# A change to a kernel

A Trainium2 kernel in raw Bass. Each change is traced through the code before it is run; then its result is given, and at the end why.

## The inputs

From the reference program:

~~~python
kernel_name = 'mk_decoder_preln_d1_seqx_r8_a776a7'
~~~

The reference program's inputs, by name, type and shape:

~~~text
x: float32 [32, 128, 128]
ctx_1024: float32 [32, 128, 128]
L0_attn_gamma: float32 [128]
L0_attn_beta: float32 [128]
L0_attn_W_qkv: float32 [384, 128]
L0_attn_W_out: float32 [128, 128]
L0_ffn_w_gate: float32 [512, 128]
L0_ffn_w_up: float32 [512, 128]
L0_ffn_w_down: float32 [128, 512]
~~~

## The kernel

This version passes the check below. Parts that the changes do not touch are left out, as marked.

~~~python
import struct
from contextlib import ExitStack
import concourse.bass as bass
from concourse import mybir
F32 = mybir.dt.float32
BF16 = mybir.dt.bfloat16
ALU = mybir.AluOpType
ACT = mybir.ActivationFunctionType
AX = mybir.AxisListType
B, S, D = 32, 128, 128
H = 16
HD = D // H
FF = 512
FC = FF // 128
# ... lines 15 to 18 left out
ROUND = 1.5 * 2.0**23
T = 2
NG = B // T
NT = T * S
HPC = 4
CH = H // HPC
CPG = T * CH
# ... lines 26 to 29 left out
RING = 4
SLOT_K = [(0, 3), (3, 2), (5, 1)]
# ... lines 32 to 69 stand in the diff
    if step in ("s2", "c2"):
# ... lines 71 to 87 stand in the diff
TABLE, PER_BODY = ordinals()
class Group:
    def __init__(self, v, ref):
        self.v, self.ref, self.b = v, ref, ref % 2
    def nth(self, bank, key, i):
        return (self.v - self.ref) * PER_BODY[bank] + TABLE[bank, key, i, self.ref]
def wait(eng, sem, value):
    if not isinstance(value, int) or value > 0:
# ... lines 96 to 105 stand in the diff
        n = pair * 2 + LOOP_FROM
        body(n, LOOP_FROM)
        body(n + 1, LOOP_FROM + 1)
    for n in range(LOOP_TO, LAST + 1):
        body(n, n)
def build(nc, x, ctx_k, ctx_t, gamma, beta, w_qk, w_v, w_o, w_gate, w_up, w_down, out):
    with ExitStack() as stack:
        def sb(name, shape, dt=F32):
            return stack.enter_context(nc.sbuf_tensor(name, shape, dt))
        def sem(name):
            return stack.enter_context(nc.semaphore(name))
        bank = {n: stack.enter_context(nc.psum_tensor(f"bank_{n}", [128, 512], F32))
                for n in ("p10", "p11", "p20", "p21", "pv", "a", "b", "c")}
        filled = {n: sem(f"filled_{n}") for n in bank if n != "pv"}
        taken = {n: sem(f"taken_{n}") for n in bank}
        ring_used = sem("ring_used")
        ident = sb("ident", [128, 128])
        ident_b = sb("ident_b", [128, 128], BF16)
        mask_qk = sb("mask_qk", [128, 128], BF16)
# ... lines 125 to 130 stand in the diff
        wv = sb("wv", [128, 128])
        wo = sb("wo", [128, 128])
        wraw = sb("wraw", [128, 3, FF])
# ... lines 134 to 140 left out
        x_in = sb("x_in", [128, 2, T, D])
        s_bn = sb("s_bn", [128, 2, T, 6])
        s_mv = sb("s_mv", [128, 2, T, 2])
        s_small = sb("s_small", [128, 2, 8, T])
        y = sb("y", [128, 2, T, D])
        z = sb("z", [128, 2, T, D])
        base = sb("base", [128, 2, T, D])
# ... lines 148 to 156 left out
        s_oT = sb("s_oT", [128, T, 512])
        s_rs = sb("s_rs", [128, T, H])
        s_o = sb("s_o", [128, T, D])
        s_onT = sb("s_onT", [128, T, S])
        x1 = sb("x1", [128, 2, T, D])
        x1c = sb("x1c", [128, 2, T, D])
        c_bn = sb("c_bn", [128, 2, T, 6])
        c_mv = sb("c_mv", [128, 2, T, 2])
        c_small = sb("c_small", [128, 2, 3, T])
# ... lines 166 to 175 left out
        c_oT = sb("c_oT", [128, T, 512])
# ... lines 177 to 180 left out
        f_mv = sb("f_mv", [128, 2, T, 2])
        f_small = sb("f_small", [128, 2, 12, T])
# ... lines 183 to 187 left out
        xqT = sb("xqT", [128, 2, NT], BF16)
# ... lines 189 to 191 left out
        hr = sb("hr", [128, T, FF])
        hq = sb("hq", [128, T, FF], BF16)
        hT = sb("hT", [128, T, FC, 128], BF16)
# ... lines 195 to 201 left out
        pool_set = sem("pool_set")
        stacks_set = sem("stacks_set")
        weights = sem("weights")
        weight_sums = sem("weight_sums")
        x_loaded = sem("x_loaded")
# ... lines 207 to 212 stand in the diff
        s_maxed = sem("s_maxed")
        s_mspilled = sem("s_mspilled")
        s_mrow = sem("s_mrow")
        s_norm = sem("s_norm")
        c_loaded = sem("c_loaded")
# ... lines 218 to 223 stand in the diff
        c_stacked = sem("c_stacked")
        c_mspilled = sem("c_mspilled")
        c_mrow = sem("c_mrow")
        c_norm = sem("c_norm")
        f_stats = sem("f_stats")
        f_scales = sem("f_scales")
        f_maxed = sem("f_maxed")
        f_square = sem("f_square")
        f_hidden = sem("f_hidden")
        f_quant = sem("f_quant")
        written = sem("written")
# ... lines 235 to 241 stand in the diff
                eng.wait_ge(pool_set, 1)
            wait(eng, sem_, value)
        x_v = x.rearrange("(g t) s d -> g s t d", t=T)
        out_v = out.rearrange("(g t) s d -> g s t d", t=T)
# ... lines 246 to 253 stand in the diff
        def _(sp):
            for dst, src in ((wqk[:], w_qk), (wv[:], w_v), (wo[:], w_o), (wraw[:, 0, :], w_gate),
                             (wraw[:, 1, :], w_up), (wraw[:, 2, :], w_down), (gam[:], gamma), (bet[:], beta)):
                sp.dma_start(dst, src).then_inc(consts_in, 16)
            def load_stacks(g, spill, q_stack, k_stack, sem_):
# ... lines 259 to 261 left out
                for slot, part in SLOT_Q:
                    sp.dma_start(q_rows[slot * HD:(slot + 1) * HD, g.b, :],
                                 parts[g.b, 0, part * HD:(part + 1) * HD, :]).then_inc(sem_, 16)
                for slot, n in SLOT_K:
# ... lines 266 to 275 stand in the diff
                             s_parts[:, g.b].rearrange("p s c n -> p (s c) n")).then_inc(s_spilled, 16)
                wait_alone(sp, s_spilled, 16 * (g.v + 1))
                if g.ref >= 2:
                    before = Group(g.v - 2, g.ref - 2)
# ... lines 280 to 292 stand in the diff
                sp.dma_start(c_spill[g.b].rearrange("s c p n -> p (s c) n"),
                             c_parts[:, g.b].rearrange("p s c n -> p (s c) n")).then_inc(c_spilled, 16)
                wait_alone(sp, c_spilled, 16 * (g.v + 1))
                if g.ref >= 2:
                    before = Group(g.v - 2, g.ref - 2)
                    wait_alone(sp, filled["p20"], before.nth("p20", "c2", CPG - 2) + 1)
                    wait_alone(sp, filled["p21"], before.nth("p21", "c2", CPG - 1) + 1)
                load_stacks(g, c_spill, c_q, c_k, c_stacked)
            def max_rows(a, mspill, mspilled, key):
                q_stack, row = attn[a][0], attn[a][4]
                def step(g, t):
                    wait_alone(sp, taken["b"], g.nth("b", key, t) + 1)
                    wait_alone(sp, mrow[a], 16 * (T * g.v + t - 2 * T + 1))
                    sp.dma_start(mspill[g.b, :, t, :], row[:, g.b, t, :]).then_inc(mspilled, 16)
                    wait_alone(sp, mspilled, 16 * (T * g.v + t + 1))
# ... lines 308 to 320 stand in the diff
        @block.gpsimd
        def _(pool):
            nc.gpsimd.memset(ident[:], 0.0).then_inc(pool_set, 1)
            nc.gpsimd.memset(ident_b[:], 0.0).then_inc(pool_set, 1)
            nc.gpsimd.memset(mask_qk[:], 0.0).then_inc(pool_set, 1)
# ... lines 326 to 349 stand in the diff
                nc.gpsimd.tensor_scalar(small[:, g.b, 0, :], var, 1.0, EPS, ALU.mult, ALU.add).then_inc(sem_, 1)
                nc.gpsimd.tensor_scalar(small[:, g.b, 2, :], mean, -1.0, 0.0, ALU.mult, ALU.add).then_inc(sem_, 1)
                wait_alone(pool, sem_, n * g.v + 1)
# ... lines 353 to 365 stand in the diff
                nc.gpsimd.tensor_tensor(sm[:, 4, :], sm[:, 3, :], s_mv[:, g.b, :, 1], ALU.mult).then_inc(s_scales, 1)
                wait_alone(pool, s_scales, at + 5)
                nc.gpsimd.tensor_scalar(sm[:, 5, :], sm[:, 4, :], 1.0, EPS, ALU.mult, ALU.add).then_inc(s_scales, 1)
# ... lines 369 to 373 left out
                for t in range(T):
                    nc.gpsimd.tensor_scalar(z[:, g.b, t, :], x_in[:, g.b, t, :], scalar(s_small, g, 2, t),
                                            scalar(s_small, g, 7, t), ALU.add, ALU.mult).then_inc(s_scales, 1)
# ... lines 377 to 390 stand in the diff
                cat = g.v * N_CCTX
                wait_alone(pool, c_ctx, cat)
# ... lines 393 to 399 left out
                nc.gpsimd.tensor_tensor(parts[:, 2, :], rest, parts[:, 1, :], ALU.subtract).then_inc(c_ctx, 1)
                for t in range(T):
# ... lines 402 to 422 stand in the diff
                                            ALU.add, ALU.mult).then_inc(f_scales, 1)
                wait_alone(pool, f_maxed, N_FMAX * g.v + 1)
                nc.gpsimd.tensor_tensor(sm[:, 3, :], sm[:, 1, :], f_max[:, g.b], ALU.mult).then_inc(f_scales, 1)
# ... lines 426 to 443 left out
                wait_alone(pool, f_scales, at + 11 + 2 * T)
                nc.gpsimd.tensor_scalar(sm[:, 10, :], sm[:, 9, :], wc[:, 0:1], 0.0, ALU.mult, ALU.add)\
                    .then_inc(f_scales, 1)
# ... lines 447 to 478 stand in the diff
            def exps(key):
                def step(g, i):
                    name = f"p2{i % 2}"
                    act.wait_ge(filled[name], g.nth(name, key, i) + 1)
                    nth = g.nth("ring", key, i)
                    wait(act, ring_used, nth - RING + 1)
                    slot = (CPG * (0 if key == "c2" else 1) + i) % RING
                    nc.scalar.activation(ring[:, slot, :], bank[name][:], ACT.Exp, scale=SCALE)\
                        .then_inc(taken[name], 1)
                return step
            def take_pv(key, step2, oT, okey):
                def step(g, i):
# ... lines 491 to 493 left out
                    act.wait_ge(ring_used, g.nth("ring", step2, i) + 1)
                    if g.ref >= 1:
# ... lines 496 to 514 stand in the diff
            def free(name, g, key, i):
                wait(pe, taken[name], g.nth(name, key, i))
            def first_scores(a, key):
                q, k = attn[a][0], attn[a][1]
                def step(g, i):
# ... lines 520 to 524 left out
                    if a == "s":
                        mm(bank[name][:].rearrange("p (j k) -> p j k", j=HPC), ident_b[:],
                           mask_qk[:].unsqueeze(1).to_broadcast([128, HPC, S]), start=True, stop=False,
                           skip_group_check=True)
                    for j in range(HPC):
                        last = mm(bank[name][:, j * S:(j + 1) * S], q[0:DATA_ROWS, g.b, c * HPC + j, tok],
                                  k[0:DATA_ROWS, g.b, c * HPC + j, tok], start=(a == "c"), stop=True,
                                  skip_group_check=True)
                    last.then_inc(filled[name], 1)
                return step
            def max_turn(a, key):
                neg = attn[a][3]
                def step(g, t):
                    free("b", g, key, t)
                    for p in range(2):
                        name = f"p1{p}"
                        pe.wait_ge(taken[name], g.nth(name, a + "1", t * CH + CH - 2 + p) + 1)
                    tr(bank["b"][0:H, 0:S // 2].bitcast(BF16), neg[:, g.b, t, :], ident_b[:])\
                        .then_inc(filled["b"], 1)
                return step
            def second_scores(a, key):
                q, k = attn[a][0], attn[a][1]
                def step(g, i):
# ... lines 548 to 552 left out
                    if a == "s":
                        mm(bank[name][:].rearrange("p (j k) -> p j k", j=HPC), ident_b[:],
                           mask_kq[:].unsqueeze(1).to_broadcast([128, HPC, S]), start=True, stop=False,
                           skip_group_check=True)
                    for j in range(HPC):
                        last = mm(bank[name][:, j * S:(j + 1) * S], k[0:ROWS, g.b, c * HPC + j, tok],
                                  q[0:ROWS, g.b, c * HPC + j, tok], start=(a == "c"), stop=True,
                                  skip_group_check=True)
                    last.then_inc(filled[name], 1)
                return step
            def products(a, key):
                v = attn[a][2]
                key2 = a + "2"
                def step(g, i):
# ... lines 567 to 582 left out
            def turn_o(g, t, key, step, oT):
                free("b", g, key, t)
                pe.wait_ge(taken["pv"], g.nth("pv", step, t * CH) + 1)
# ... lines 586 to 641 stand in the diff
                    last = mm(bank["c"][:, 0:D], hT[:, t, c, :], wq[:, 2, c * D:(c + 1) * D],
                              start=(c == 0), stop=(c == FC - 1))
                last.then_inc(filled["c"], 1)
            pe.wait_ge(weights, 1)
            pe.wait_ge(pool_set, POOL_SET)
# ... lines 647 to 658 stand in the diff
            for st, value in ((s_q, 0.0), (s_k, ONE_PAIR)):
                V.memset(st[32:ROWS].rearrange("p b h n -> p (b h n)").bitcast(F32), value).then_inc(stacks_set, 1)
# ... lines 661 to 683 left out
            def stats(src, bn, mv, sem_, n, g):
                for t in range(T):
                    V.bn_stats(bn[:, g.b, t, :], src[:, g.b, t, :]).then_inc(sem_, 1)
# ... lines 687 to 697 stand in the diff
                rest, parts = s_rest[:, g.b], s_parts[:, g.b]
                V.tensor_tensor(rest, bank["a"][:].rearrange("p (s n) -> p s n", s=2), parts[:, :, 0, :], ALU.subtract).then_inc(taken["a"], 1)
                dve.wait_ge(taken["a"], g.nth("a", "qk", 0) + 1)
                V.tensor_copy(parts[:, :, 1, :], rest).then_inc(s_lo, 1)
                dve.wait_ge(s_lo, N_SLO * g.v + 1)
                V.tensor_tensor(parts[:, :, 2, :], rest, parts[:, :, 1, :], ALU.subtract).then_inc(s_lo, 1)
            def maxima(a, key):
                neg = attn[a][3]
                def step(g, i):
                    name, t, c = f"p1{i % 2}", i // CH, i % CH
                    dve.wait_ge(filled[name], g.nth(name, key, i) + 1)
                    if g.ref >= 2 and c == 0:
                        dve.wait_ge(filled["b"], Group(g.v - 2, g.ref - 2).nth("b", a + "mT", t) + 1)
                    V.tensor_reduce(neg[:, g.b, t, c * HPC:(c + 1) * HPC],
                                    bank[name][:].rearrange("p (j k) -> p j k", j=HPC), AX.X, ALU.max,
                                    negate=True).then_inc(taken[name], 1)
                return step
            def max_take(a, key, mspilled):
                row = attn[a][4]
                def step(g, t):
# ... lines 718 to 722 left out
            def normalise(g, t, key, rs, o, sem_, per):
                heads = bank["b"][:].rearrange("p (h c) -> p h c", c=32)
                dve.wait_ge(filled["b"], g.nth("b", key, t) + 1)
                wait(dve, sem_, per * (T * g.v + t))
                V.reciprocal(rs[:, t, :], heads[:, :, HD]).then_inc(sem_, 1)
# ... lines 728 to 747 stand in the diff
                V.tensor_tensor(rest, bank["a"][:, 0:NT], parts[:, 0, :], ALU.subtract).then_inc(taken["a"], 1)
                dve.wait_ge(taken["a"], g.nth("a", "qT", 0) + 1)
                V.tensor_copy(parts[:, 1, :], rest).then_inc(c_lo, 1)
                dve.wait_ge(c_lo, N_CLO * g.v + 1)
                V.tensor_tensor(parts[:, 2, :], rest, parts[:, 1, :], ALU.subtract).then_inc(c_lo, 1)
            def cout(g, t):
                at = 2 * (T * g.v + t)
                normalise(g, t, "cOT", c_rs, c_o, c_norm, 2).then_inc(taken["b"], 1)
                dve.wait_ge(taken["b"], g.nth("b", "cOT", t) + 1)
# ... lines 757 to 782 stand in the diff
                V.tensor_tensor(hid[:, t, :], relu2[:, t, :], bank["c"][:], ALU.mult).then_inc(f_hidden, 1)
# ... lines 784 to 790 stand in the diff
                dve.wait_ge(f_hidden, at + 2)
                V.reciprocal(sm[:, 2:3], sm[:, 1:2]).then_inc(f_hidden, 1)
                dve.wait_ge(f_hidden, at + 3)
                V.tensor_scalar(sm[:, 3:4], sm[:, 2:3], f_small[:, g.b, 11, t:t + 1], None, ALU.mult)\
                    .then_inc(f_hidden, 1)
                V.tensor_scalar(sm[:, 4:5], sm[:, 1:2], wc[:, 1:2], None, ALU.mult).then_inc(f_hidden, 1)
# ... lines 797 to 817 stand in the diff
    import concourse.bacc as bacc
    from concourse.bass_utils import run_bass_kernel_spmd
# ... lines 820 to 844 left out
~~~

## The check

Each version is built for the chip and then run in the instruction-level simulator with its race detector on. The run must end, and the outputs must be finite and agree with the reference within bounds. A version can fail by a data race, a semaphore race, a deadlock, NaN or inf, wrong values, a read of memory that it has not written, or a refusal by the build. The simulator fills memory that was never written with NaN and refuses most reads of bytes that still belong to an earlier tile.

## Change 1, to the kernel above

~~~diff
--- before.py
+++ after.py
@@ -32,38 +32,44 @@
 SLOT_Q = [(0, 0), (1, 0), (2, 0), (3, 1), (4, 1), (5, 2)]
 ONE_PAIR = struct.unpack("f", struct.pack("I", 0x3F803F80))[0]
 LOADS = len(SLOT_K) + len(SLOT_Q)
-LAG = {"xload": -1, "snorm": -1, "sproj": -1, "ssplit": -1, "s1": 0, "smax": 0, "s2": 0, "spv": 0, "sout": 0,
-       "xnorm": 1, "xproj": 1, "c1": 2, "cmax": 2, "c2": 3, "cpv": 3, "cout": 3,
-       "fnorm": 3, "fturn": 3, "fup": 4, "fhid": 4, "fdown": 4}
-def lag(step, i):
-    return LAG[step] + (step == "sout" and i == T - 1)
+FIRST_HALF = {
+    0: ([("zT", 0, -1)], [("cmT", 1, 3), ("sP", 0, 1), ("sbase", 0, 0), ("cmax", 1, 3)]),
+    1: ([("sOT", 1, 1), ("sadd", 0, 1)], [("qk", 0, -1), ("snorm", 1, 1)]),
+    2: ([("sOn", 1, 1), ("v", 0, -1)], [("split", 0, -1), ("xqT", 0, 4)]),
+    3: ([("sP", 1, 1)], [("gu", 0, 4), ("sadd", 1, 1)]),
+    4: ([("smT", 0, 0), ("xstats", 0, 1)], [("fmul", 0, 4), ("smax", 0, 0), ("xload", 0, -2)]),
+    5: ([("gu", 1, 4)], [("hq", 0, 4)]),
+    6: ([("cOT", 0, 3), ("fmul", 1, 4)], [("hT", 0, 4), ("cout", 0, 3)]),
+    7: ([("dn", 0, 4)], [("hq", 1, 4)])}
+SECOND_HALF = {
+    0: ([("y", 0, 4), ("hT", 1, 4)], [("smT", 1, 0), ("smax", 1, 0)]),
+    1: ([("dn", 1, 4), ("xctx", 0, 1)], [("qT", 0, 1)]),
+    2: ([("y", 1, 4), ("cOT", 1, 3)], [("cout", 1, 3), ("xsplit", 0, 1)]),
+    3: ([("fstats", 0, 3)], [("xkeep", 0, 1)]),
+    4: ([("cmT", 0, 2)], [("sstats", 0, -2), ("cmax", 0, 2)]),
+    5: ([("fmax", 0, 3)], []),
+    6: ([("sOT", 0, 0)], [("snorm", 0, 0)]),
+    7: ([("sOn", 0, 0), ("finv", 0, 3)], [])}
 def order():
-    steps = [("xload", 0)]
-    for i in range(CPG):
-        steps.append(("s1", i))
-        steps.append(("c2", i))
-        if i:
-            steps.append(("cpv", i - 1))
-        steps += {0: [("fup", 0)], 1: [("sout", T - 1)], 2: [("fhid", 0), ("fup", 1)],
-                  3: [("fdown", 0), ("snorm", 0)], 4: [("smax", 0), ("fhid", 1)], 5: [("cout", 0), ("fdown", 1)],
-                  7: [("sproj", 0)]}.get(i, [])
-    steps.append(("cpv", CPG - 1))
-    for i in range(CPG):
-        steps.append(("s2", i))
-        steps.append(("c1", i))
-        if i:
-            steps.append(("spv", i - 1))
-        steps += {0: [("smax", 1), ("ssplit", 0)], 1: [("cout", T - 1)], 2: [("fnorm", 0), ("xnorm", 0)],
-                  5: [("cmax", 0), ("sout", 0)], 6: [("xproj", 0)], 7: [("fturn", 0)]}.get(i, [])
-    steps += [("spv", CPG - 1), ("cmax", 1)]
+    steps = []
+    for half, first, second, v, lags in ((FIRST_HALF, "s1", "c2", "cpv", (0, 3)),
+                                         (SECOND_HALF, "c1", "s2", "spv", (2, 0))):
+        for i in range(CPG):
+            steps.append((first, i, lags[0]))
+            steps += half[i][0]
+            steps.append((second, i, lags[1]))
+            steps += half[i][1]
+            if i:
+                steps.append((v, i - 1, lags[1]))
+        steps.append((v, CPG - 1, lags[1]))
     return steps
 STEPS = order()
-FIRST, LAST = min(LAG.values()), NG - 1 + max(LAG.values())
-LOOP_FROM = max(LAG.values()) + 1
-LOOP_TO = LOOP_FROM + (NG - 1 + min(LAG.values()) - LOOP_FROM + 1) // 2 * 2
-USES = {"sproj": [("a", "zT"), ("a", "qk"), ("c", "v")], "smax": [("b", "smT")], "cmax": [("b", "cmT")],
-        "sout": [("b", "sOT"), ("b", "sOn"), ("b", "sP")], "cout": [("b", "cOT")], "xproj": [("a", "qT")],
-        "fturn": [("a", "xqT")], "fup": [("a", "g"), ("c", "u")], "fhid": [("a", "hT")], "fdown": [("c", "dn")]}
+LAGS = [lag for _, _, lag in STEPS]
+FIRST, LAST = min(LAGS), NG - 1 + max(LAGS)
+LOOP_FROM = max(LAGS) + 2
+LOOP_TO = LOOP_FROM + (NG - 1 + min(LAGS) - LOOP_FROM + 1) // 2 * 2
+USES = {"zT": ["a"], "qk": ["a"], "v": ["c"], "smT": ["b"], "cmT": ["b"], "sOT": ["b"], "sOn": ["b"], "sP": ["c"],
+        "cOT": ["b"], "qT": ["a"], "xqT": ["a"], "gu": ["a", "c"], "hT": ["a"], "dn": ["c"]}
 def fills(step, i):
     if step in ("s1", "c1"):
         return [(f"p1{i % 2}", step)]
@@ -71,17 +77,17 @@
         return [(f"p2{i % 2}", step), ("ring", step)]
     if step in ("spv", "cpv"):
         return [("pv", step)] if i % CH == 0 else []
-    return USES.get(step, [])
+    return [(bank, step) for bank in USES.get(step, [])]
 def ordinals():
     count, table, per = {}, {}, {}
     for n in range(FIRST, LAST + 1):
-        for step, i in STEPS:
-            g = n - lag(step, i)
+        for step, i, lag in STEPS:
+            g = n - lag
             if 0 <= g < NG:
                 for bank, key in fills(step, i):
                     table[bank, key, i, g] = count.get(bank, 0)
                     count[bank] = count.get(bank, 0) + 1
-    for step, i in STEPS:
+    for step, i, _ in STEPS:
         for bank, _ in fills(step, i):
             per[bank] = per.get(bank, 0) + 1
     return table, per
@@ -96,10 +102,9 @@
         eng.wait_ge(sem, value)
 def run_bodies(eng, step_of):
     def body(n, ref):
-        for step, i in STEPS:
-            r = ref - lag(step, i)
-            if 0 <= r < NG and step in step_of:
-                step_of[step](Group(n - lag(step, i), r), i)
+        for step, i, lag in STEPS:
+            if 0 <= ref - lag < NG and step in step_of:
+                step_of[step](Group(n - lag, ref - lag), i)
     for n in range(FIRST, LOOP_FROM):
         body(n, n)
     with eng.Fori(0, (LOOP_TO - LOOP_FROM) // 2) as pair:
@@ -125,6 +130,7 @@
         mask_kq = sb("mask_kq", [128, 128], BF16)
         ones = sb("ones", [128, 128])
         minus_half = sb("minus_half", [128, T])
+        minus_round = sb("minus_round", [128, 1])
         gam = sb("gam", [128, 1])
         bet = sb("bet", [128, 1])
         wqk = sb("wqk", [128, 2, 128])
@@ -207,6 +213,7 @@
         s_stats = sem("s_stats")
         s_scales = sem("s_scales")
         s_lo = sem("s_lo")
+        s_based = sem("s_based")
         s_hi = sem("s_hi")
         s_spilled = sem("s_spilled")
         s_stacked = sem("s_stacked")
@@ -218,6 +225,7 @@
         c_stats = sem("c_stats")
         c_scales = sem("c_scales")
         c_ctx = sem("c_ctx")
+        c_kept = sem("c_kept")
         c_hi = sem("c_hi")
         c_lo = sem("c_lo")
         c_spilled = sem("c_spilled")
@@ -235,7 +243,7 @@
         attn = {"s": (s_q, s_k, s_v, s_neg, s_row, s_oT), "c": (c_q, c_k, c_v, c_neg, c_row, c_oT)}
         stacked = {"s": s_stacked, "c": c_stacked}
         mrow = {"s": s_mrow, "c": c_mrow}
-        POOL_SET, WEIGHT_STEPS = 14, 15
+        POOL_SET, WEIGHT_STEPS = 15, 15
         def wait_alone(eng, sem_, value):
             if not isinstance(value, int):
                 value = eng.to_reg(value)
@@ -246,8 +254,8 @@
         ctx_k_v = ctx_k.rearrange("(g t) s d -> g s t d", t=T)
         ctx_t_v = ctx_t.rearrange("p (g n) -> g p n", n=NT)
         block = stack.enter_context(nc.Block())
-        N_SSTATS, N_SSCALES, N_SLO = 2 * T, 9 + 2 * T, 2
-        N_CSTATS, N_CSCALES, N_CCTX, N_CLO = 2 * T, 4 + T, 4 + T, 2
+        N_SSTATS, N_SSCALES, N_SLO = 2 * T, 8 + 2 * T, 2
+        N_CSTATS, N_CSCALES, N_CCTX, N_CLO = 2 * T, 3 + T, 4 + T, 2
         N_FSTATS, N_FSCALES, N_FMAX = 2 * T, 13 + 2 * T, 2
         N_HID, N_NORM = 6, 2 * T
         @block.sync
@@ -266,10 +274,10 @@
                     sp.dma_start(k_rows[slot * HD:(slot + n) * HD, g.b, :],
                                  parts[g.b, 1, 0:n * HD, :]).then_inc(sem_, 16)
             def xload(g, i):
-                wait_alone(sp, s_scales, (g.v - 1) * N_SSCALES)
+                wait_alone(sp, s_based, g.v - 1)
                 wait_alone(sp, x_loaded, 16 * g.v)
                 sp.dma_start(x_in[:, g.b, :, :], x_v[g.v]).then_inc(x_loaded, 16)
-            def ssplit(g, i):
+            def split(g, i):
                 wait_alone(sp, s_lo, N_SLO * (g.v + 1))
                 wait_alone(sp, s_stacked, 16 * LOADS * (g.v - 1))
                 sp.dma_start(s_spill[g.b].rearrange("s c p n -> p (s c) n"),
@@ -280,13 +288,12 @@
                     wait_alone(sp, filled["p20"], before.nth("p20", "s2", CPG - 2) + 1)
                     wait_alone(sp, filled["p21"], before.nth("p21", "s2", CPG - 1) + 1)
                 load_stacks(g, s_spill, s_q, s_k, s_stacked)
-            def xnorm(g, i):
-                if g.ref >= 2:
-                    before = Group(g.v - 2, g.ref - 2)
+            def ctx_load(g, i):
+                if g.ref >= 2:
                     wait_alone(sp, c_ctx, N_CCTX * (g.v - 1))
                 sp.dma_start(c_kT[:, g.b, :], ctx_t_v[g.v]).then_inc(c_loaded, 16)
                 sp.dma_start(c_kn[:, g.b, :, :], ctx_k_v[g.v]).then_inc(c_loaded, 16)
-            def xproj(g, i):
+            def xsplit(g, i):
                 wait_alone(sp, c_lo, N_CLO * (g.v + 1))
                 wait_alone(sp, c_ctx, N_CCTX * (g.v + 1))
                 wait_alone(sp, c_stacked, 16 * LOADS * (g.v - 1))
@@ -308,13 +315,13 @@
                     sp.dma_start(q_stack[MAX_ROW:MAX_ROW + 1, g.b, :, t * S:(t + 1) * S],
                                  mspill[g.b:g.b + 1, :, t, :]).then_inc(mrow[a], 16)
                 return step
-            def fdown(g, t):
+            def y_store(g, t):
                 if t == T - 1:
                     wait_alone(sp, taken["c"], g.nth("c", "dn", t) + 1)
                     sp.dma_start(out_v[g.v], y_out[:, g.b, :, :]).then_inc(written, 16)
             sp.wait_ge(stacks_set, 2)
             sp.wait_ge(pool_set, POOL_SET)
-            run_bodies(sp, {"xload": xload, "ssplit": ssplit, "xnorm": xnorm, "xproj": xproj, "fdown": fdown,
+            run_bodies(sp, {"xload": xload, "split": split, "xkeep": ctx_load, "xsplit": xsplit, "y": y_store,
                             "smax": max_rows("s", s_mspill, s_mspilled, "smT"),
                             "cmax": max_rows("c", c_mspill, c_mspilled, "cmT")})
             sp.wait_ge(written, 16 * NG)
@@ -326,24 +333,25 @@
             nc.gpsimd.memset(mask_kq[:], 0.0).then_inc(pool_set, 1)
             nc.gpsimd.memset(ones[:], 1.0).then_inc(pool_set, 1)
             nc.gpsimd.memset(minus_half[:], -0.5).then_inc(pool_set, 1)
-            pool.wait_ge(pool_set, 6)
+            nc.gpsimd.memset(minus_round[:], -ROUND).then_inc(pool_set, 1)
+            pool.wait_ge(pool_set, 7)
             for m in (ident, ident_b):
                 nc.gpsimd.affine_select(out=m[:], in_=m[:], compare_op=ALU.not_equal, fill=1.0, base=0,
                                         pattern=[[-1, 128]], channel_multiplier=1).then_inc(pool_set, 1)
             for m, sign in ((mask_qk, 1), (mask_kq, -1)):
                 nc.gpsimd.affine_select(out=m[:], in_=m[:], compare_op=ALU.is_ge, fill=MASKED, base=0,
                                         pattern=[[-sign, 128]], channel_multiplier=sign).then_inc(pool_set, 1)
-            pool.wait_ge(pool_set, 10)
+            pool.wait_ge(pool_set, 11)
             for m, sign in ((mask_qk, 1), (mask_kq, -1)):
                 nc.gpsimd.affine_select(out=m[:], in_=m[:], compare_op=ALU.is_ge, fill=MASKED, base=WINDOW,
                                         pattern=[[sign, 128]], channel_multiplier=-sign).then_inc(pool_set, 1)
-            pool.wait_ge(pool_set, 12)
+            pool.wait_ge(pool_set, 13)
             for st, value in ((c_q, 0.0), (c_k, ONE_PAIR)):
                 nc.gpsimd.memset(st[32:ROWS].rearrange("p b h n -> p (b h n)").bitcast(F32), value)\
                     .then_inc(pool_set, 1)
             def scalar(t_, g, k, t):
                 return t_[:, g.b, k, t:t + 1]
-            def xnorm_scales(g, small, mv, sem_, n, stats, n_stats):
+            def norm_scales(g, small, mv, sem_, n, stats, n_stats):
                 wait_alone(pool, stats, n_stats * (g.v + 1))
                 wait_alone(pool, sem_, n * g.v)
                 var, mean = mv[:, g.b, :, 1], mv[:, g.b, :, 0]
@@ -353,13 +361,13 @@
                 nc.gpsimd.tensor_tensor(small[:, g.b, 1, :], small[:, g.b, 0, :], minus_half[:], ALU.pow)\
                     .then_inc(sem_, 1)
                 wait_alone(pool, sem_, n * g.v + 3)
-            def snorm(g, i):
+            def sstats(g, i):
                 if g.ref >= 2:
                     before = Group(g.v - 2, g.ref - 2)
                     wait_alone(pool, filled["a"], before.nth("a", "zT", 0) + 1)
-                    wait_alone(pool, taken["b"], before.nth("b", "sP", T - 1) + 1)
+                    wait_alone(pool, s_based, g.v - 1)
                 n, at = N_SSCALES, g.v * N_SSCALES
-                xnorm_scales(g, s_small, s_mv, s_scales, n, s_stats, N_SSTATS)
+                norm_scales(g, s_small, s_mv, s_scales, n, s_stats, N_SSTATS)
                 sm = s_small[:, g.b]
                 nc.gpsimd.tensor_tensor(sm[:, 3, :], sm[:, 1, :], sm[:, 1, :], ALU.mult).then_inc(s_scales, 1)
                 wait_alone(pool, s_scales, at + 4)
@@ -377,14 +385,14 @@
                 for t in range(T):
                     nc.gpsimd.tensor_scalar(y[:, g.b, t, :], x_in[:, g.b, t, :], scalar(s_small, g, 2, t),
                                             scalar(s_small, g, 1, t), ALU.add, ALU.mult).then_inc(s_scales, 1)
-                wait_alone(pool, s_scales, at + 8 + 2 * T)
-                nc.gpsimd.tensor_tensor(base[:, g.b], x_in[:, g.b], y[:, g.b], ALU.add).then_inc(s_scales, 1)
-            def xnorm(g, i):
-                n, at = N_CSCALES, g.v * N_CSCALES
+            def sbase(g, i):
+                wait_alone(pool, s_scales, N_SSCALES * (g.v + 1))
+                if g.ref >= 2:
+                    wait_alone(pool, taken["c"], Group(g.v - 2, g.ref - 2).nth("c", "sP", T - 1) + 1)
+                nc.gpsimd.tensor_tensor(base[:, g.b], x_in[:, g.b], y[:, g.b], ALU.add).then_inc(s_based, 1)
+            def xctx(g, i):
                 if g.ref >= 2:
                     before = Group(g.v - 2, g.ref - 2)
-                    wait_alone(pool, filled["a"], before.nth("a", "qT", 0) + 1)
-                    wait_alone(pool, c_norm, N_NORM * (g.v - 1))
                     wait_alone(pool, ring_used, before.nth("ring", "c2", CPG - 1) + 1)
                     wait_alone(pool, c_spilled, 16 * (g.v - 1))
                 wait_alone(pool, c_loaded, 32 * (g.v + 1))
@@ -402,21 +410,28 @@
                     nc.gpsimd.tensor_scalar(c_v[:, g.b, t, :, 0:HD],
                                             c_kn[:, g.b, t, :].rearrange("p (h d) -> p h d", h=H),
                                             1.0, 0.0, ALU.mult, ALU.add).then_inc(c_ctx, 1)
-                xnorm_scales(g, c_small, c_mv, c_scales, n, c_stats, N_CSTATS)
+            def xstats(g, i):
+                n = N_CSCALES
+                if g.ref >= 2:
+                    wait_alone(pool, filled["a"], Group(g.v - 2, g.ref - 2).nth("a", "qT", 0) + 1)
+                norm_scales(g, c_small, c_mv, c_scales, n, c_stats, N_CSTATS)
                 for t in range(T):
                     nc.gpsimd.tensor_scalar(c_qn[:, g.b, t, :].rearrange("p (d h) -> p d h", h=H),
                                             x1[:, g.b, t, :].rearrange("p (h d) -> p d h", h=H),
                                             scalar(c_small, g, 2, t), scalar(c_small, g, 1, t),
                                             ALU.add, ALU.mult).then_inc(c_scales, 1)
-                nc.gpsimd.tensor_scalar(x1c[:, g.b], x1[:, g.b], 1.0, 0.0, ALU.mult, ALU.add).then_inc(c_scales, 1)
-            def fnorm(g, i):
+            def xkeep(g, i):
+                wait_alone(pool, taken["c"], g.nth("c", "sP", T - 1) + 1)
+                wait_alone(pool, c_norm, N_NORM * (g.v - 1))
+                nc.gpsimd.tensor_scalar(x1c[:, g.b], x1[:, g.b], 1.0, 0.0, ALU.mult, ALU.add).then_inc(c_kept, 1)
+            def fstats(g, i):
                 n, at = N_FSCALES, g.v * N_FSCALES
                 if g.ref >= 2:
                     before = Group(g.v - 2, g.ref - 2)
                     wait_alone(pool, filled["a"], before.nth("a", "xqT", 0) + 1)
                     wait_alone(pool, f_hidden, T * N_HID * (g.v - 1))
                     wait_alone(pool, taken["c"], before.nth("c", "dn", T - 1) + 1)
-                xnorm_scales(g, f_small, f_mv, f_scales, n, f_stats, N_FSTATS)
+                norm_scales(g, f_small, f_mv, f_scales, n, f_stats, N_FSTATS)
                 sm = f_small[:, g.b]
                 for t in range(T):
                     nc.gpsimd.tensor_scalar(xc[:, g.b, t, :], x2[:, g.b, t, :], scalar(f_small, g, 2, t), 1.0,
@@ -447,32 +462,30 @@
                 wait_alone(pool, f_scales, at + 12 + 2 * T)
                 nc.gpsimd.tensor_scalar(sm[:, 11, :], sm[:, 10, :], 127.0, 0.0, ALU.mult, ALU.add)\
                     .then_inc(f_scales, 1)
-            def fup(g, t):
-                wait_alone(pool, f_hidden, N_HID * (T * g.v + t) + 6)
-                if g.ref >= 1:
-                    wait_alone(pool, filled["a"], Group(g.v - 1, g.ref - 1).nth("a", "hT", t) + 1)
-                nc.gpsimd.tensor_scalar(hq[:, t, :], hr[:, t, :], -ROUND, 1.0, ALU.add, ALU.mult).then_inc(f_quant, 1)
             pool.wait_ge(weights, 6)
-            run_bodies(pool, {"snorm": snorm, "xnorm": xnorm, "fnorm": fnorm, "fup": fup})
+            run_bodies(pool, {"sstats": sstats, "sbase": sbase, "xctx": xctx, "xstats": xstats, "xkeep": xkeep,
+                              "fstats": fstats})
         @block.scalar
         def _(act):
             act.wait_ge(consts_in, 16 * 8)
-            def sproj(g, i):
+            def xn_turn(g, i):
                 act.wait_ge(filled["a"], g.nth("a", "zT", 0) + 1)
                 if g.ref >= 2:
                     act.wait_ge(filled["c"], Group(g.v - 2, g.ref - 2).nth("c", "v", 0) + 1)
                 nc.scalar.activation(xnT[:, g.b, :], bank["a"][:, 0:NT], ACT.Identity, bias=bet[:, 0:1],
                                      scale=gam[:, 0:1]).then_inc(taken["a"], 1)
+            def qk_high(g, i):
                 act.wait_ge(filled["a"], g.nth("a", "qk", 0) + 1)
                 wait(act, s_spilled, 16 * (g.v - 1))
                 nc.scalar.copy(s_parts[:, g.b, :, 0, :], bank["a"][:].rearrange("p (s n) -> p s n", s=2)).then_inc(s_hi, 1)
+            def v_take(g, i):
                 act.wait_ge(filled["c"], g.nth("c", "v", 0) + 1)
                 act.wait_ge(weights, 6)
                 if g.ref >= 2:
                     act.wait_ge(ring_used, Group(g.v - 2, g.ref - 2).nth("ring", "s2", CPG - 1) + 1)
                 nc.scalar.copy(s_v[:, g.b, :, :, 0:HD].rearrange("p t h d -> p (t h) d"),
                                bank["c"][:, 0:NT].rearrange("p (a d) -> p a d", d=HD)).then_inc(taken["c"], 1)
-            def xproj(g, i):
+            def q_high(g, i):
                 act.wait_ge(filled["a"], g.nth("a", "qT", 0) + 1)
                 wait(act, c_spilled, 16 * (g.v - 1))
                 nc.scalar.copy(c_parts[:, g.b, 0, 0, :], bank["a"][:, 0:NT]).then_inc(c_hi, 1)
@@ -496,19 +509,37 @@
                         act.wait_ge(filled["b"], Group(g.v - 1, g.ref - 1).nth("b", okey, t) + 1)
                     nc.scalar.copy(oT[:, t, :], bank["pv"][:]).then_inc(taken["pv"], 1)
                 return step
-            def sout(g, t):
+            def on_turn(g, t):
                 act.wait_ge(filled["b"], g.nth("b", "sOn", t) + 1)
                 nc.scalar.copy(s_onT[:, t, :], bank["b"][:, 0:S]).then_inc(taken["b"], 1)
-            def fup(g, t):
-                act.wait_ge(filled["a"], g.nth("a", "g", t) + 1)
+            def xq_turn(g, i):
+                act.wait_ge(filled["a"], g.nth("a", "xqT", 0) + 1)
+                if g.ref >= 2:
+                    act.wait_ge(filled["c"], Group(g.v - 2, g.ref - 2).nth("c", "gu", T - 1) + 1)
+                nc.scalar.copy(xqT[:, g.b, :], bank["a"][:, 0:NT // 2].bitcast(BF16)).then_inc(taken["a"], 1)
+            def gate(g, t):
+                act.wait_ge(filled["a"], g.nth("a", "gu", t) + 1)
                 wait(act, f_square, T * g.v + t - 1)
                 nc.scalar.activation(relu[:, t, :], bank["a"][:], ACT.Relu).then_inc(taken["a"], 1)
-                act.wait_ge(taken["a"], g.nth("a", "g", t) + 1)
+                act.wait_ge(taken["a"], g.nth("a", "gu", t) + 1)
                 wait(act, f_hidden, N_HID * (T * g.v + t - T) + 1)
                 nc.scalar.activation(relu2[:, t, :], relu[:, t, :], ACT.Square).then_inc(f_square, 1)
-            run_bodies(act, {"sproj": sproj, "xproj": xproj, "s2": exps("s2"), "c2": exps("c2"),
+            def h_round(g, t):
+                act.wait_ge(pool_set, POOL_SET)
+                act.wait_ge(f_hidden, N_HID * (T * g.v + t) + 6)
+                if g.ref >= 1:
+                    act.wait_ge(filled["a"], Group(g.v - 1, g.ref - 1).nth("a", "hT", t) + 1)
+                nc.scalar.activation(hq[:, t, :], hr[:, t, :], ACT.Identity, bias=minus_round[:, 0:1])\
+                    .then_inc(f_quant, 1)
+            def h_turn(g, t):
+                act.wait_ge(filled["a"], g.nth("a", "hT", t) + 1)
+                if g.ref >= 1:
+                    act.wait_ge(filled["c"], Group(g.v - 1, g.ref - 1).nth("c", "dn", t) + 1)
+                nc.scalar.copy(hT[:, t, :, :].rearrange("p c n -> p (c n)"), bank["a"][:, 0:FF // 2].bitcast(BF16))\
+                    .then_inc(taken["a"], 1)
+            run_bodies(act, {"zT": xn_turn, "qk": qk_high, "v": v_take, "qT": q_high, "xqT": xq_turn, "s2": exps("s2"), "c2": exps("c2"),
                              "spv": take_pv("spv", "s2", s_oT, "sOT"), "cpv": take_pv("cpv", "c2", c_oT, "cOT"),
-                             "sout": sout, "fup": fup})
+                             "sOn": on_turn, "gu": gate, "hq": h_round, "hT": h_turn})
         @block.tensor
         def _(pe):
             mm, tr = nc.tensor.matmul, nc.tensor.transpose
@@ -586,56 +617,62 @@
                 for c in range(CH):
                     last = tr(bank["b"][:, c * 128:(c + 1) * 128], oT[:, t, c * S:(c + 1) * S], ident[:])
                 last.then_inc(filled["b"], 1)
-            def sproj(g, i):
+            def z_turn(g, i):
                 free("a", g, "zT", 0)
                 pe.wait_ge(s_scales, N_SSCALES * g.v + 8 + T)
                 for t in range(T):
                     last = tr(bank["a"][:, t * S:(t + 1) * S], z[:, g.b, t, :], ident[:])
                 last.then_inc(filled["a"], 1)
+            def qk_project(g, i):
                 free("a", g, "qk", 0)
+                pe.wait_ge(taken["a"], g.nth("a", "zT", 0) + 1)
                 mm(bank["a"][:, 0:NT], wqk[:, 0, :], xnT[:, g.b, :], start=True, stop=True, skip_group_check=True)
                 mm(bank["a"][:, NT:2 * NT], wqk[:, 1, :], xnT[:, g.b, :], start=True, stop=True,
                    skip_group_check=True).then_inc(filled["a"], 1)
+            def v_project(g, i):
                 free("c", g, "v", 0)
+                pe.wait_ge(taken["a"], g.nth("a", "zT", 0) + 1)
                 for t in range(T):
                     last = mm(bank["c"][:, t * S:(t + 1) * S], xnT[:, g.b, t * S:(t + 1) * S], wv[:],
                               start=True, stop=True, skip_group_check=True)
                 last.then_inc(filled["c"], 1)
-            def sout(g, t):
-                turn_o(g, t, "sOT", "spv", s_oT)
+            def on_turn(g, t):
                 free("b", g, "sOn", t)
+                pe.wait_ge(taken["b"], g.nth("b", "sOT", t) + 1)
                 tr(bank["b"][:, 0:S], s_o[:, t, :], ident[:]).then_inc(filled["b"], 1)
-                free("b", g, "sP", t)
-                mm(bank["b"][:, 0:D], s_onT[:, t, :], wo[:], start=True, stop=True,
-                   skip_group_check=True).then_inc(filled["b"], 1)
-            def xproj(g, i):
+            def out_project(g, t):
+                free("c", g, "sP", t)
+                pe.wait_ge(taken["b"], g.nth("b", "sOn", t) + 1)
+                mm(bank["c"][:, 0:D], s_onT[:, t, :], wo[:], start=True, stop=True,
+                   skip_group_check=True).then_inc(filled["c"], 1)
+            def q_turn(g, i):
                 free("a", g, "qT", 0)
                 pe.wait_ge(c_scales, N_CSCALES * g.v + 3 + T)
                 for t in range(T):
                     last = tr(bank["a"][:, t * S:(t + 1) * S], c_qn[:, g.b, t, :], ident[:])
                 last.then_inc(filled["a"], 1)
-            def fturn(g, i):
+            def xq_turn(g, i):
                 free("a", g, "xqT", 0)
                 pe.wait_ge(f_scales, N_FSCALES * g.v + 8 + 2 * T)
                 view = bank["a"][:, 0:NT // 2].bitcast(BF16)
                 for t in range(T):
                     last = tr(view[:, t * S:(t + 1) * S], xq[:, g.b, t, :], ident_b[:])
                 last.then_inc(filled["a"], 1)
-            def fup(g, t):
+            def gate_up(g, t):
                 tok = slice(t * S, (t + 1) * S)
-                free("a", g, "g", t)
+                free("a", g, "gu", t)
                 pe.wait_ge(taken["a"], g.nth("a", "xqT", 0) + 1)
                 mm(bank["a"][:], xqT[:, g.b, tok], wq[:, 0, :], start=True, stop=True).then_inc(filled["a"], 1)
-                free("c", g, "u", t)
+                free("c", g, "gu", t)
                 mm(bank["c"][:], xqT[:, g.b, tok], wq[:, 1, :], start=True, stop=True).then_inc(filled["c"], 1)
-            def fhid(g, t):
+            def h_turn(g, t):
                 free("a", g, "hT", t)
                 pe.wait_ge(f_quant, T * g.v + t + 1)
                 view = bank["a"][:, 0:FF // 2].bitcast(BF16)
                 for c in range(FC):
                     last = tr(view[:, c * 128:(c + 1) * 128], hq[:, t, c * 128:(c + 1) * 128], ident_b[:])
                 last.then_inc(filled["a"], 1)
-            def fdown(g, t):
+            def down(g, t):
                 free("c", g, "dn", t)
                 pe.wait_ge(taken["a"], g.nth("a", "hT", t) + 1)
                 for c in range(FC):
@@ -647,12 +684,13 @@
             mm(bank["pv"][:, 0:3], ones[:], wsum[:], start=True, stop=True).then_inc(weight_sums, 1)
             pe.wait_ge(weights, WEIGHT_STEPS)
             run_bodies(pe, {"s1": first_scores("s", "s1"), "c1": first_scores("c", "c1"),
-                            "smax": max_turn("s", "smT"), "cmax": max_turn("c", "cmT"),
+                            "smT": max_turn("s", "smT"), "cmT": max_turn("c", "cmT"),
                             "s2": second_scores("s", "s2"), "c2": second_scores("c", "c2"),
                             "spv": products("s", "spv"), "cpv": products("c", "cpv"),
-                            "sproj": sproj, "sout": sout, "xproj": xproj,
-                            "cout": lambda g, t: turn_o(g, t, "cOT", "cpv", c_oT),
-                            "fturn": fturn, "fup": fup, "fhid": fhid, "fdown": fdown})
+                            "zT": z_turn, "qk": qk_project, "v": v_project,
+                            "sOT": lambda g, t: turn_o(g, t, "sOT", "spv", s_oT), "sOn": on_turn, "sP": out_project,
+                            "cOT": lambda g, t: turn_o(g, t, "cOT", "cpv", c_oT), "qT": q_turn,
+                            "xqT": xq_turn, "gu": gate_up, "hT": h_turn, "dn": down})
         @block.vector
         def _(dve):
             V = nc.vector
@@ -687,11 +725,11 @@
                 wait_alone(dve, sem_, n * g.v + T)
                 for t in range(T):
                     V.bn_aggr(mv[:, g.b, t, :], bn[:, g.b, t, :]).then_inc(sem_, 1)
-            def snorm(g, i):
+            def sstats(g, i):
                 dve.wait_ge(x_loaded, 16 * (g.v + 1))
                 wait(dve, s_scales, N_SSCALES * (g.v - 1))
                 stats(x_in, s_bn, s_mv, s_stats, N_SSTATS, g)
-            def ssplit(g, i):
+            def split(g, i):
                 dve.wait_ge(s_hi, g.v + 1)
                 wait(dve, s_lo, N_SLO * g.v)
                 wait(dve, s_spilled, 16 * (g.v - 1))
@@ -728,20 +766,23 @@
                 dve.wait_ge(sem_, per * (T * g.v + t) + 1)
                 return V.tensor_tensor(o[:, t, :].rearrange("p (h d) -> p h d", h=H), heads[:, :, 0:HD],
                                        rs[:, t, :].unsqueeze(2).to_broadcast([128, H, HD]), ALU.mult)
-            def sout(g, t):
+            def snorm(g, t):
                 if g.ref >= 1:
                     dve.wait_ge(filled["b"], Group(g.v - 1, g.ref - 1).nth("b", "sOn", t) + 1)
                 normalise(g, t, "sOT", s_rs, s_o, s_norm, 1).then_inc(taken["b"], 1)
-                dve.wait_ge(filled["b"], g.nth("b", "sP", t) + 1)
+            def sadd(g, t):
+                dve.wait_ge(filled["c"], g.nth("c", "sP", t) + 1)
+                dve.wait_ge(s_based, g.v + 1)
                 if g.ref >= 2:
                     dve.wait_ge(c_scales, N_CSCALES * (g.v - 1))
-                V.tensor_tensor(x1[:, g.b, t, :], bank["b"][:, 0:D], base[:, g.b, t, :], ALU.add)\
-                    .then_inc(taken["b"], 1)
-            def xnorm(g, i):
-                dve.wait_ge(taken["b"], g.nth("b", "sP", T - 1) + 1)
+                    dve.wait_ge(c_kept, g.v - 1)
+                V.tensor_tensor(x1[:, g.b, t, :], bank["c"][:, 0:D], base[:, g.b, t, :], ALU.add)\
+                    .then_inc(taken["c"], 1)
+            def xstats(g, i):
+                dve.wait_ge(taken["c"], g.nth("c", "sP", T - 1) + 1)
                 wait(dve, c_scales, N_CSCALES * (g.v - 1))
                 stats(x1, c_bn, c_mv, c_stats, N_CSTATS, g)
-            def xproj(g, i):
+            def xsplit(g, i):
                 dve.wait_ge(c_hi, g.v + 1)
                 wait(dve, c_lo, N_CLO * g.v)
                 rest, parts = c_rest[:, g.b, 0], c_parts[:, g.b, 0]
@@ -757,26 +798,23 @@
                 if g.ref >= 2:
                     dve.wait_ge(taken["c"], Group(g.v - 2, g.ref - 2).nth("c", "dn", t) + 1)
                     dve.wait_ge(f_scales, N_FSCALES * (g.v - 1))
-                dve.wait_ge(c_scales, N_CSCALES * (g.v + 1))
+                dve.wait_ge(c_kept, g.v + 1)
                 V.tensor_tensor(x2[:, g.b, t, :], c_o[:, t, :], x1c[:, g.b, t, :], ALU.add).then_inc(c_norm, 1)
-            def fnorm(g, i):
+            def fstats(g, i):
                 dve.wait_ge(c_norm, N_NORM * (g.v + 1))
                 wait(dve, f_scales, N_FSCALES * (g.v - 1))
                 stats(x2, f_bn, f_mv, f_stats, N_FSTATS, g)
+            def fmax(g, i):
                 dve.wait_ge(f_scales, N_FSCALES * g.v + 3 + T)
                 V.tensor_reduce(f_max[:, g.b, :], xc[:, g.b], AX.X, ALU.max, apply_absolute_value=True)\
                     .then_inc(f_maxed, 1)
+            def finv(g, i):
                 dve.wait_ge(f_scales, N_FSCALES * g.v + 5 + T)
                 V.reciprocal(f_inv[:, g.b, :], f_small[:, g.b, 4, :]).then_inc(f_maxed, 1)
-            def fturn(g, i):
-                dve.wait_ge(filled["a"], g.nth("a", "xqT", 0) + 1)
-                if g.ref >= 2:
-                    dve.wait_ge(filled["c"], Group(g.v - 2, g.ref - 2).nth("c", "u", T - 1) + 1)
-                V.tensor_copy(xqT[:, g.b, :], bank["a"][:, 0:NT // 2].bitcast(BF16)).then_inc(taken["a"], 1)
-            def fup(g, t):
+            def fmul(g, t):
                 at = N_HID * (T * g.v + t)
                 dve.wait_ge(f_square, T * g.v + t + 1)
-                dve.wait_ge(filled["c"], g.nth("c", "u", t) + 1)
+                dve.wait_ge(filled["c"], g.nth("c", "gu", t) + 1)
                 wait(dve, f_hidden, at)
                 wait(dve, f_quant, T * (g.v - 1) + t + 1)
                 sm = h_small[:, t, :]
@@ -784,7 +822,7 @@
                 dve.wait_ge(f_hidden, at + 1)
                 V.tensor_reduce(sm[:, 0:1], hid[:, t, :], AX.X, ALU.max, apply_absolute_value=True)\
                     .then_inc(taken["c"], 1)
-                dve.wait_ge(taken["c"], g.nth("c", "u", t) + 1)
+                dve.wait_ge(taken["c"], g.nth("c", "gu", t) + 1)
                 dve.wait_ge(f_scales, N_FSCALES * (g.v + 1))
                 V.tensor_scalar(sm[:, 1:2], sm[:, 0:1], f_small[:, g.b, 10, t:t + 1], EPS, ALU.mult, ALU.max)\
                     .then_inc(f_hidden, 1)
@@ -797,21 +835,15 @@
                 dve.wait_ge(f_hidden, at + 5)
                 V.tensor_scalar(hr[:, t, :], hid[:, t, :], sm[:, 3:4], ROUND, ALU.mult, ALU.add)\
                     .then_inc(f_hidden, 1)
-            def fhid(g, t):
-                dve.wait_ge(filled["a"], g.nth("a", "hT", t) + 1)
-                if g.ref >= 1:
-                    dve.wait_ge(filled["c"], Group(g.v - 1, g.ref - 1).nth("c", "dn", t) + 1)
-                V.tensor_copy(hT[:, t, :, :].rearrange("p c n -> p (c n)"), bank["a"][:, 0:FF // 2].bitcast(BF16))\
-                    .then_inc(taken["a"], 1)
-            def fdown(g, t):
+            def y_sum(g, t):
                 dve.wait_ge(filled["c"], g.nth("c", "dn", t) + 1)
                 wait(dve, written, 16 * (g.v - 1))
                 V.scalar_tensor_tensor(out=y_out[:, g.b, t, :], in0=bank["c"][:, 0:D], scalar=h_small[:, t, 4:5],
                                        in1=x2[:, g.b, t, :], op0=ALU.mult, op1=ALU.add).then_inc(taken["c"], 1)
-            run_bodies(dve, {"snorm": snorm, "ssplit": ssplit, "s1": maxima("s", "s1"), "c1": maxima("c", "c1"),
+            run_bodies(dve, {"sstats": sstats, "split": split, "s1": maxima("s", "s1"), "c1": maxima("c", "c1"),
                              "smax": max_take("s", "smT", s_mspilled), "cmax": max_take("c", "cmT", c_mspilled),
-                             "sout": sout, "xnorm": xnorm, "xproj": xproj, "cout": cout, "fnorm": fnorm,
-                             "fturn": fturn, "fup": fup, "fhid": fhid, "fdown": fdown})
+                             "snorm": snorm, "sadd": sadd, "xstats": xstats, "xsplit": xsplit, "cout": cout,
+                             "fstats": fstats, "fmax": fmax, "finv": finv, "fmul": fmul, "y": y_sum})
 def kernel(x, ctx_1024, L0_attn_gamma, L0_attn_beta, L0_attn_W_qkv, L0_attn_W_out, L0_ffn_w_gate, L0_ffn_w_up,
            L0_ffn_w_down):
     import numpy as np
~~~

### Trace

1. The hunks in order.
 - Step tables: `LAG` gives way to `FIRST_HALF`/`SECOND_HALF`; `sP` moves from bank b to c; bounds and `ordinals` use per-entry lags.
 - `run_bodies`: lag taken from the tuple.
 - SBUF `minus_round`; semaphores `s_based`, `c_kept`; `POOL_SET` 15; `N_SSCALES` 8+2T, `N_CSCALES` 3+T.
 - SP: `xload` waits `s_based`; `split`, `xsplit`, `y_store` renamed; the context load becomes `ctx_load`, registered under `"xkeep"`.
 - Pool: memset and renumbered waits; `sstats`, `sbase`, `xctx`, `xstats`, `xkeep`, `fstats` split apart; `fup` removed.
 - ACT: `xn_turn`, `qk_high`, `v_take`, `q_high` split; `xq_turn`, `h_round`, `h_turn` arrive from DVE and Pool.
 - PE: steps split, with explicit `taken` waits; `sP` on bank c.
 - DVE: `snorm`/`sadd`, `fmax`/`finv` split; `fturn`, `fhid` removed.

2. Bounds. Lags run from -2 to 4, so `FIRST` = -2, `LAST` = 19, `LOOP_FROM` = 6, and `LOOP_TO` = 6 + (15-2-6+1)//2*2 = 14. The loop covers bodies 6 to 13. Groups there run from 6-4 = 2 to 13+2 = 15, so no group is invalid. Does `nth` stay linear for `Group(g.v - 2, g.ref - 2)`? For the same step at ref body 6 this refers to body 4. There the lag-4 steps have group 0 and the lag -2 steps have group 6, so body 4 is already full. Linearity holds. Body parity also matches.

3. Constants. Pool memsets number 7, then four selects reach 11, two more reach 13, and two stack memsets reach 15: the waits 7, 11, 13 and `POOL_SET` = 15 agree. `s_scales` loses the base increment: eight small results plus 2T make 12. `c_scales` loses the `x1c` increment: 3+T = 5. Counts agree.

4. `base`, `y` and `x_in`. `sbase` for group n waits `s_scales` at 12(n+1), which `sstats` of body n-2 reached. It waits on `taken["c"]` for `sP` of n-2 before overwriting `base`. `sstats` of group n+2 waits `s_based` at n+1, after `sbase` of group n has read `y`. `xload` of the same group has the same wait. `sadd` has `dve.wait_ge(s_based, g.v + 1)`. Closed.

5. Bank c with `sP`. Fill order per body: sP0(1), v(-1), sP1(1), gu0, gu1, dn0, dn1. Each begins with `free("c", ...)`, and the takers are `sadd`, `v_take`, the reduce in `fmul`, and `y_sum`. `sadd` of t=0 stands right after the fill, in slot 1, before `v` needs the bank in slot 2. Can `s_onT[t]` be overwritten under `sP`? The overwriting copy waits for the next group's `sOn` fill, which PE issues after `sP`; the Trainium skill's PSUM and TensorE pages state that matmuls complete in program order. Closed.

6. `h_round`. `minus_round` is memset by Pool and ACT waits `POOL_SET`. The input `hr` is waited on through `f_hidden` +6, and the old `hq` reader through `filled["a"]` of hT of the previous group. ACT takes a `[128,1]` bias, and reads of PSUM by ACT in `xq_turn` and `h_turn` are permitted for any dtype. Closed.

7. `x1` and `x1c`. `xkeep` waits `taken["c"]` for sP 1 and `c_norm` for groups up to v-2. With lag 1 in body n that is group n-3, whose `cout` 1 (lag 3) is in slot 2 of the second half, before `xkeep` in slot 3. `sadd` waits both `c_scales` and `c_kept` before reusing `x1`. Closed.

8. The context load on SP. Where does `ctx_load` stand against its consumers? `run_bodies` calls each engine's functions in `STEPS` order. The second half holds, for lag 1:
 - slot 1: `xctx`, then `qT`;
 - slot 2: `xsplit`;
 - slot 3: `xkeep`.
 SP's table maps `"xkeep": ctx_load` and `"xsplit": xsplit`. So for group g SP issues `xsplit(g)` first and `ctx_load(g)` after it.

9. Body 1, group 0, by hand. SP reaches `xsplit(0)`:
 - `wait_alone(sp, c_lo, N_CLO * (g.v + 1))` is 2. Pool's `xstats` (first half, slot 4) precedes `xctx`, so `c_qn`, the `qT` transpose, `q_high` and DVE `xsplit` can run, and this wait can be met.
 - `wait_alone(sp, c_ctx, N_CCTX * (g.v + 1))` is (4+2)*1 = 6. The printed increments of `c_ctx` are Pool's, in `xctx`.
 Pool's `xctx(0)` skips its `g.ref >= 2` waits and reaches `wait_alone(pool, c_loaded, 32 * (g.v + 1))` = 32. `c_loaded` is raised only by the two DMAs of `ctx_load`, each 16. SP cannot issue `ctx_load(0)` until the `c_ctx` wait passes.
 The cycle is: SP `xsplit(0)` waits on Pool `xctx(0)`, which waits on SP `ctx_load(0)`, which sits behind `xsplit(0)` in SP's own program.

10. Is the cycle broken anywhere? A preload before `run_bodies` would break it, but SP has only the constant DMAs and the waits on `stacks_set` and `pool_set` there. Could an earlier body load group 0? `xkeep` has a single entry, lag 1, so the first `ctx_load` is that of body 1. Lines left out inside `xctx` come after the `c_loaded` wait in Pool's order, so they cannot supply the count. In the old order SP loaded at `xnorm` in slot 2 and split at `xproj` in slot 6, both lag 1, so the load came first. The rename put the load under a step after the split. The blocking is independent of timing.

11. Remaining long waits. Pool's `fstats` stalls on `f_maxed` until DVE `finv` in slot 7. DVE's steps between them include `sstats`, whose `s_scales` wait concerns group n+1, computed in body n-1; `snorm` 0 depends on PE and ACT. No second cycle appears there. `cmT` 1 in slot 0 follows c1 7 of the previous body, and `smT` 1 follows s1 7; both closed by the `p1` `taken` waits.

12. Weighing. No unordered access was found in bodies -2 to 1, and the new operands are legal. The one fault is the SP/Pool cycle at group 0, met on every schedule before any output is stored: y comes only with lag 4. The forecast is a hang with SP waiting on `c_ctx` and Pool on `c_loaded`.

Verdict before the run: it deadlocks (chance of passing: 3 in 100).

### Result

The version deadlocked.

~~~text
DeadlockException: Deadlock detected!
simulate(): machine quiescent with 17 timeline(s) still parked — deadlock:
  Core 0: PL waits for SP, SP waits for PL.
  The program has branches, so an instruction said to be still to come may never run.
  Core 0: PL is stuck at I-985 (
~~~

## Trying a fix

Steps 8 and 9 found this. The message's SP-PL cycle is theirs: PL likely waits on `c_loaded`, SP on `c_ctx`. I-985 is PL's; the cut hides its wait. Repair: key `ctx_load` to `xctx`, its consumer's step, ahead of `xsplit`.

~~~diff
--- before.py
+++ after.py
@@ -322,5 +322,5 @@
             sp.wait_ge(stacks_set, 2)
             sp.wait_ge(pool_set, POOL_SET)
-            run_bodies(sp, {"xload": xload, "split": split, "xkeep": ctx_load, "xsplit": xsplit, "y": y_store,
+            run_bodies(sp, {"xload": xload, "split": split, "xctx": ctx_load, "xsplit": xsplit, "y": y_store,
                             "smax": max_rows("s", s_mspill, s_mspilled, "smT"),
                             "cmax": max_rows("c", c_mspill, c_mspilled, "cmT")})
~~~

SP now issues the context load in slot 1 and reaches `xsplit` in slot 2, so Pool's wait for 32 can be met. Both keys have lag 1, so no count changes. The load still waits for `c_ctx` of two groups earlier, and `xsplit` orders successive loads on `c_loaded`. The remaining risk is a second fault in the later steps, which the hang kept from running. Chance of passing: 77 in 100.

The patched version passed the check.

The run confirms that with `"xctx": ctx_load` the kernel ends, without races and with outputs within bounds; the patched version was not run on a chip. The patch cures the fault: the load now precedes the wait that depends on it, and no wait or count changed. It gives up no part of the change. The key `xstats`, an earlier step with a single entry at lag 1, would also keep that order; `sP` or `sadd`, with two entries at lag 1, would issue the load twice per group. No other printed place needs mending.

## Why change 1 failed

`run_bodies` calls each engine's functions in `STEPS` order, so a key in an engine's table fixes where that engine issues the work. A load must be issued before its own engine waits for whatever consumes it. In the old order `xnorm` loaded in slot 2 and `xproj` split in slot 6, which protected the same waits.

A chip would be harmed too (not run): these are the kernel's own waits, and the Trainium skill's page on debugging hangs lists unsatisfiable semaphore waits as a cause.

The trace in hindsight. Step 9 decided it, with step 8 supplying the slot order.

Step 11 is false in "concerns group n+1, computed in body n-1". DVE's `sstats` at lag -2 handles group n+2 in body n and waits `N_SSCALES * (g.v - 1)` = 12(n+1). That covers groups 0 to n, and Pool's `sstats` of group n stands in body n-2. Its conclusion of no second cycle there survives.

The patched version's run shows that no other deadlock remained in the check, and that `sP` on bank c and `h_round` on ACT meet it.

To carry over. When steps are split and renamed in a schedule that every engine walks in one order, check that, slot and lag taken together, each group's load is issued ahead of any step where the same engine waits for that load's consumer, starting from the first group.
